# A change to a kernel

A Trainium2 kernel in raw Bass. Each change is traced through the code before it is run; then its result is given, and at the end why.

## The inputs

The reference program's inputs, by name, type and shape:

~~~text
x: float32 [128, 128, 128]
adj: int32 [128, 128, 128]
L0_gnn_W: float32 [128, 128]
L0_gnn_a_1: float32 [128, 1]
L0_gnn_a_2: float32 [128, 1]
L0_gnn_a_12: float32 [128, 128]
L0_gnn_W_1: float32 [128, 128]
L0_gnn_W_2: float32 [128, 128]
L0_ffn_W1: float32 [128, 512]
L0_ffn_b1: float32 [512]
L0_ffn_Wg: float32 [512, 8]
L0_ffn_bg: float32 [8]
L0_ffn_Wd: float32 [8, 512, 128]
L0_ffn_bd: float32 [8, 128]
~~~

## The kernel

This version passes the check below. Parts that the changes do not touch are left out, as marked.

~~~python
from contextlib import ExitStack
import concourse.bass as bass
from concourse import mybir
F32 = mybir.dt.float32
I32 = mybir.dt.int32
BF16 = mybir.dt.bfloat16
# ... lines 7 to 18 stand in the diff
class Group:
    def __init__(self, n, ring):
        self.n, self.ring = n, ring % RING
        self.two = self.ring % 2
def slots(eng, emit, n_groups, depth, peeled):
    looped = (n_groups - peeled) // RING * RING
# ... lines 25 to 31 left out
def back(t, by, n_groups):
    n = t.n - by
    if isinstance(n, int) and not 0 <= n < n_groups:
        return None
    return Group(n, t.ring - by)
def after(eng, sem, g, ago=0, per=1, last=None):
    n = (g.n - ago + 1) * per
    if isinstance(n, int):
        if n <= 0:
            return
        if last is not None:
            n = min(n, last * per)
    eng.wait_ge(sem, n)
def build(nc, x, adj, g_w, g_a1, g_a2, g_a12, g_w1, g_w2, f_w1, f_b1, f_wg, f_bg, f_wd, f_bd, rows, out):
    NB = x.shape[0]
    C = x.shape[2]
    HID = f_w1.shape[1]
    NE = f_wd.shape[0]
    NCH = HID // P
    NG = NB // TPG
    N = TPG * P
    TOKENS = NB * P
    REGION = TOKENS + P
# ... lines 55 to 61 stand in the diff
            return ctx.enter_context(nc.sbuf_tensor(name, shape, dt))
        def sem(name):
            return ctx.enter_context(nc.semaphore(name))
        w_sb, a12_sb = sb("w_sb", [P, C]), sb("a12_sb", [P, C])
        a_sb = sb("a_sb", [P, 2])
        wT, a12T, a12wT = sb("wT", [P, C]), sb("a12T", [P, C]), sb("a12wT", [P, C])
        pair = sb("pair", [P, C])
        uv = sb("uv", [P, 2])
# ... lines 70 to 76 stand in the diff
        ident = sb("ident", [P, P])
        ones_row = sb("ones_row", [1, P])
        before = sb("before", [P, P], BF16)
# ... lines 80 to 82 left out
        first = sb("first", [P, NE])
        carry_i = sb("carry_i", [P, NE], I32)
        carry = sb("carry", [P, NE])
# ... lines 86 to 96 left out
        turn = sb("turn", [1, RING])
        used_spare = [0]
        xb = sb("xb", [P, RING, TPG, C])
        adjb = sb("adjb", [P, 2, TPG, P], I32)
        maskb = sb("maskb", [P, 2, TPG, P])
# ... lines 102 to 110 left out
        lg = sb("lg", [P, 2, TPG, P])
        relu = sb("relu", [P, 2, TPG, P])
        nmax = sb("nmax", [P, 2, TPG])
        pr = sb("pr", [P, 2, TPG, P])
        psumr = sb("psumr", [P, 2, TPG])
        rsum = sb("rsum", [P, 2, TPG])
        pT = sb("pT", [P, 2, N])
        ex = sb("ex", [P, 2, TPG, C])
        rr = sb("rr", [P, 2, TPG, C])
        rowb = sb("rowb", [P, RING, TPG, ROW])
        bn2 = sb("bn2", [P, 2, TPG, 6])
        ve2 = sb("ve2", [P, 2, TPG])
# ... lines 123 to 128 stand in the diff
        ge = sb("ge", [P, 2, TPG, NE])
        gs = sb("gs", [P, 2, TPG])
        hit = sb("hit", [P, 2, TPG, NE])
        hmx = sb("hmx", [P, 2, TPG])
        hot = sb("hot", [P, 2, TPG, NE], BF16)
        pos = sb("pos", [P, 2, TPG, NE])
        pos2 = sb("pos2", [P, 2, TPG, NE])
        dest = sb("dest", [P, 2, TPG])
        desti = sb("desti", [P, RING, TPG], I32)
# ... lines 138 to 149 left out
        row_tab = sb("row_tab", [P, NT], I32)
        wd_tab = sb("wd_tab", [P, NT], I32)
        padf = sb("padf", [P, NE])
        padi = sb("padi", [P, NE], I32)
# ... lines 154 to 159 stand in the diff
        ps_v = ps[:, B_SM, 0:TPG]
        ps_gate = ps[:, B_SM, 64:64 + TPG * NE].rearrange("p (t e) -> p t e", e=NE)
        ps_rank = ps[:, B_SM, 128:128 + TPG * NE].rearrange("p (t e) -> p t e", e=NE)
        ps_tot = ps[:, B_SM, 192:192 + NE]
        def bank(b):
            return ps[:, b, :].rearrange("p (t c) -> p t c", t=TPG)
        w_loaded = sem("w_loaded")
        consts = sem("consts")
        setup_pe, setup_dve = sem("setup_pe"), sem("setup_dve")
        x_in = [sem(f"x_in{i}") for i in range(RING)]
        adj_in = [sem(f"adj_in{i}") for i in range(2)]
        names = ["stats", "var_eps", "rstd_ok", "fn_ok", "fT_ps", "fT_ok", "g_ps", "gT_ok", "f2_ps", "f2_ok", "vcol_ok",
# ... lines 172 to 178 stand in the diff
        pads_sent = sem("pads_sent")
        pad0_sent = sem("pad0_sent")
        tab = sem("tab")
# ... lines 182 to 188 stand in the diff
                eng.wait_ge(s, n)
            if any(not isinstance(n, int) for _, n in waits):
                one = spare[:, used_spare[0]:used_spare[0] + 1]
                used_spare[0] += 1
                if eng.engine == mybir.EngineType.Pool:
                    nc.gpsimd.tensor_tensor(one, half[0:1, 0:1], half[0:1, 0:1], ALU.add)
                else:
                    nc.vector.memset(one, 0.0)
        def plain(eng, wait):
            if wait:
                eng.wait_ge(*wait)
        def of(sem_, g, ago=0, per=1):
            n = (g.n - ago + 1) * per
            return None if isinstance(n, int) and n <= 0 else (sem_, n)
        def landed(sem_, g, per, ago=0):
            if isinstance(g.n, int):
                n = ((g.n - g.two) // 2 + 1 - ago // 2) * 16 * per
                return (sem_, n) if n > 0 else None
            return (sem_, (g.n + (2 - g.two - ago)) * (8 * per))
        block = ctx.enter_context(nc.Block())
        x_g = x.rearrange("(g t) n c -> g n t c", t=TPG)
        adj_g = adj.rearrange("(g t) n m -> g n t m", t=TPG)
        out_rows = out.rearrange("b n c -> (b n) c")
# ... lines 212 to 221 stand in the diff
            sp.dma_start(wd[:].rearrange("p (e h c) -> p e h c", e=NE, h=NCH),
                         f_wd.rearrange("e (h p) c -> p e h c", p=P)).then_inc(w_loaded, 16)
            def load(t):
# ... lines 225 to 227 left out
                after(sp, S["elu_pos"], g, RING)
                sp.dma_start(xb[:, g.ring], x_g[g.n] if isinstance(g.n, int) else
                             x_g[bass.ds(g.n, 1)].rearrange("o n t c -> (o n) t c")).then_inc(x_in[g.ring], 16)
                after(sp, S["mask_ok"], g, 2)
                sp.dma_start(adjb[:, g.two], adj_g[g.n] if isinstance(g.n, int) else
                             adj_g[bass.ds(g.n, 1)].rearrange("o n t c -> (o n) t c")).then_inc(adj_in[g.two], 16)
            slots(sp, load, NG, 0, PEEL1)
            for s in sent:
                sp.wait_ge(s, 16 * TPG * NG // 2)
            sp.wait_ge(pads_sent, 16 * NE)
            sp.wait_ge(pad0_sent, 16)
            sp.wait_ge(tab, 14)
            def load_rows(t):
# ... lines 241 to 247 stand in the diff
            slots(sp, load_rows, NQ, 0, PEEL2)
            for i in range(2):
                sp.wait_ge(out_sent[i], 16 * TPG * NQ // 2)
        @block.gpsimd
        def _(pool):
            nc.gpsimd.memset(ident[:], 0.0).then_inc(consts, 1)
            nc.gpsimd.memset(before[:], 0.0).then_inc(consts, 1)
            nc.gpsimd.memset(ones_bf[:], 1.0).then_inc(consts, 1)
            nc.gpsimd.memset(ones_row[:], 1.0).then_inc(consts, 1)
            nc.gpsimd.memset(half[:], -0.5).then_inc(consts, 1)
            nc.gpsimd.memset(upto[:], 1.0).then_inc(consts, 1)
            nc.gpsimd.memset(padrow[:], 0.0).then_inc(consts, 1)
            nc.gpsimd.iota(first_i[:], pattern=[[-1, NE]], base=NE, channel_multiplier=0).then_inc(consts, 1)
            nc.gpsimd.iota(carry_i[:], pattern=[[REGION, NE]], base=0, channel_multiplier=0).then_inc(consts, 1)
# ... lines 262 to 274 stand in the diff
            nc.gpsimd.tensor_copy(carry[:], carry_i[:]).then_inc(consts, 1)
            nc.gpsimd.tensor_copy(region0[:], carry_i[:]).then_inc(consts, 1)
# ... lines 277 to 291 stand in the diff
                    return
                hold(pool, of(S[stats], g))
# ... lines 294 to 299 stand in the diff
                    return
                hold(pool, of(S["x2_ok"], g), of(S["tok_next"], g, 1))
                nc.gpsimd.tensor_copy(rowb[:, g.ring, :, TOKEN].bitcast(I32), tok[:]).then_inc(S["tok_ok"], 1)
                hold(pool, of(S["tok_ok"], g))
                nc.gpsimd.tensor_scalar(tok[:], tok[:], float(N), None, ALU.add).then_inc(S["tok_next"], 1)
                hold(pool, of(S["desti_ok"], g), of(S["prob_ok"], g), of(S["rstd2_ok"], g),
                     landed(sent[g.two], g, TPG, 2))
                for b in range(TPG):
                    nc.gpsimd.indirect_dma_start(
# ... lines 309 to 320 stand in the diff
                nc.gpsimd.indirect_dma_start(
# ... lines 322 to 344 stand in the diff
            pe.wait_ge(setup_dve, 2)
            nc.tensor.matmul(ps[:, 1, 0:C], a12T[:], wT[:], start=True, stop=True)
            nc.tensor.matmul(ps[:, 1, 256:258], wT[:], a_sb[:], start=True, stop=True)
            nc.tensor.matmul(ps[:, 1, 320:320 + NE], ones_row[:], bg[0:1, :], start=True, stop=True).then_inc(setup_pe, 1)
            pe.wait_ge(setup_dve, 5)
            nc.tensor.matmul(ps[:, 2, 0:C], wT[:], a12wT[:], start=True, stop=True).then_inc(setup_pe, 1)
            pe.wait_ge(setup_dve, 6)
            def t_fT(t):
                g = back(t, 1, NG)
# ... lines 354 to 361 stand in the diff
            def t_g(t):
                g = back(t, 1, NG)
                if g is None:
# ... lines 365 to 370 stand in the diff
                if g is None:
                    return
                after(pe, S["f2_ok"], g, 1)
                after(pe, S["gl_ok"], g, 5)
                for b in range(TPG):
                    f_b = fT[:, g.ring, b * P:(b + 1) * P]
# ... lines 377 to 379 left out
            def t_lg(t):
# ... lines 381 to 385 left out
                for b in range(TPG):
                    m = nc.tensor.matmul(bank(B_L)[:, b, :], gT[:, g.two, b * P:(b + 1) * P],
                                         fT[:, g.ring, b * P:(b + 1) * P], start=True, stop=True)
                m.then_inc(S["lg_ps"], 1)
            def t_pT(t):
                g = back(t, 3, NG)
                if g is None:
# ... lines 393 to 399 stand in the diff
            def t_hout(t):
                g = back(t, 3, NG)
                if g is None:
                    return
                after(pe, S["pT_ok"], g)
                after(pe, S["f2_ok"], g)
                after(pe, S["elu_pos"], g, 1)
                after(pe, S["expm"], g, 1)
                for b in range(TPG):
                    nc.tensor.matmul(bank(B_H)[:, b, :], fT[:, g.ring, b * P:(b + 1) * P], w1g[:], start=True, stop=False)
                    m = nc.tensor.matmul(bank(B_H)[:, b, :], pT[:, g.two, b * P:(b + 1) * P], f2[:, g.ring, b, :],
                                         start=False, stop=True)
                m.then_inc(S["hout_ps"], 1)
            def t_xT(t):
                g = back(t, 5, NG)
                if g is None:
# ... lines 416 to 421 stand in the diff
            def t_hid(t, chunks):
                g = back(t, 5, NG)
                if g is None:
                    return
                after(pe, S["xT_ok"], g)
                for h in chunks:
                    n = g.n * NCH + h - 1
                    if not (isinstance(n, int) and n <= 0):
# ... lines 430 to 447 stand in the diff
                if g is None:
                    return
                after(pe, S["hot_ok"], g)
                after(pe, S["vcol_ok"], g, -5, last=NG)
                for b in range(TPG):
                    nc.tensor.matmul(ps_rank[:, b, :], before[:], hot[:, g.two, b, :], start=True, stop=(b == 0))
                    for a in range(b):
                        nc.tensor.matmul(ps_rank[:, b, :], ones_bf[:], hot[:, g.two, a, :], start=False,
                                         stop=(a == b - 1))
                for b in range(TPG):
# ... lines 458 to 478 stand in the diff
                after(pe, C_["xT"], q, 1)
                for b in range(TPG):
# ... lines 481 to 487 stand in the diff
                for h in chunks:
                    n = q.n * NCH + h - 1
                    if not (isinstance(n, int) and n <= 0):
                        pe.wait_ge(C_["hid"], n)
# ... lines 492 to 498 stand in the diff
                after(pe, C_["out"], q, 2)
                for b in tiles:
                    w = pe.value_load(wd_tab[0:1, bass.ds(q.n * TPG + b, 1)], min_val=0, max_val=NE - 1)
                    nc.tensor.matmul(bank(B_Y + q.two)[:, b, :], ones_row[:], bd[0:1, bass.ds(w * C, C)],
                                     start=True, stop=False)
                    for h in range(NCH):
                        m = nc.tensor.matmul(bank(B_Y + q.two)[:, b, :], chT[:, q.two, h, b * P:(b + 1) * P],
                                             wd[:, bass.ds(w * (NCH * C) + h * C, C)], start=False,
                                             stop=(h == NCH - 1))
                    m.then_inc(C_["y_ps"], 1)
# ... lines 509 to 516 left out
        def _(act):
            act.wait_ge(setup_dve, 6)
            def a_fT(t):
# ... lines 520 to 523 left out
                after(act, S["hout_ps"], g, RING)
                nc.scalar.copy(fT[:, g.ring], ps[:, B_TR, :]).then_inc(S["fT_ok"], 1)
            def a_gT(t):
                g = back(t, 1, NG)
                if g is None:
                    return
# ... lines 530 to 535 stand in the diff
                    return
                after(act, S["lg_ps"], g)
                after(act, S["vcol_ok"], g)
                after(act, S["leaky_ok"], g, 2)
                for b in range(TPG):
                    m = nc.scalar.activation(relu[:, g.two, b, :], bank(B_L)[:, b, :], ACT.Relu,
                                             bias=vcol[:, g.two, b:b + 1], scale=1.0 - SLOPE)
                m.then_inc(S["relu_ok"], 1)
# ... lines 544 to 553 left out
            def a_expm(t):
                g = back(t, 3, NG)
                if g is None:
                    return
                after(act, S["hout_ps"], g)
                after(act, S["x2_ok"], g, 2)
                nc.scalar.activation(ex[:, g.two], bank(B_H), ACT.Exp).then_inc(S["expm"], 1)
            def a_xT(t):
# ... lines 562 to 564 left out
                after(act, S["xT_ps"], g)
                after(act, S["hid_ps"], g, 2, NCH)
                nc.scalar.copy(xT[:, g.two], ps[:, B_TR, :]).then_inc(S["xT_ok"], 1)
            def a_gelu(t, chunks):
# ... lines 569 to 575 stand in the diff
                                         bias=b1f[:, h:h + 1]).then_inc(S["hid_ok"], 1)
            def a_gate(t):
# ... lines 578 to 580 left out
                after(act, S["gd_ok"], g)
                after(act, S["gs_ok"], g, 2)
# ... lines 583 to 599 stand in the diff
                for h in range(NCH):
                    act.wait_ge(C_["hid_ps"], q.n * NCH + (h + 1))
                    nc.scalar.activation(chT[:, q.two, h, :], ps[:, B_HID + h % 2, :], ACT.Gelu,
                                         bias=b1f[:, h:h + 1]).then_inc(C_["hid"], 1)
            slots(act, c_gelu, NQ, DEPTH2, PEEL2)
        @block.vector
        def _(dve):
            V = nc.vector
            dve.wait_ge(setup_pe, 1)
            V.tensor_copy(wT[:], ps[:, 0, 0:P]).then_inc(setup_dve, 1)
            V.tensor_copy(a12T[:], ps[:, 0, P:2 * P]).then_inc(setup_dve, 1)
            dve.wait_ge(setup_pe, 2)
            V.tensor_copy(a12wT[:], ps[:, 1, 0:C]).then_inc(setup_dve, 1)
            V.tensor_copy(uv[:], ps[:, 1, 256:258]).then_inc(setup_dve, 1)
# ... lines 614 to 620 stand in the diff
                    dve.wait_ge(x_in[g.ring], 16 * (g.n // RING + 1))
                else:
                    dve.wait_ge(x_in[g.ring], (g.n + (RING - g.ring)) * (16 // RING))
            def d_stats(t):
# ... lines 625 to 628 left out
                after(dve, S["var_eps"], g, 2)
# ... lines 630 to 635 stand in the diff
                m.then_inc(S["stats"], 1)
# ... lines 637 to 646 left out
            def d_f2(t):
# ... lines 648 to 651 left out
                after(dve, S["relu_ok"], g, 2)
# ... lines 653 to 659 stand in the diff
                after(dve, S["relu_ok"], g)
# ... lines 661 to 670 stand in the diff
            def d_probs(t):
                g = back(t, 3, NG)
                if g is None:
# ... lines 674 to 690 stand in the diff
                    return
                after(dve, S["hout_ps"], g)
                after(dve, S["x2_ok"], g, 2)
                after(dve, S["expm"], g)
# ... lines 695 to 704 stand in the diff
                    return
                after(dve, S["x2_ok"], g)
# ... lines 707 to 712 stand in the diff
                m.then_inc(S["stats2"], 1)
            def d_norm2(t):
# ... lines 715 to 718 left out
                after(dve, S["xT_ps"], g, 2)
                for b in range(TPG):
                    m = V.tensor_scalar(xn2[:, g.two, b, :], rowb[:, g.ring, b, 0:C], rowb[:, g.ring, b, MEAN:MEAN + 1],
                                        rowb[:, g.ring, b, RSTD:RSTD + 1], ALU.subtract, ALU.mult)
# ... lines 723 to 781 stand in the diff
                done[0] += 1
                ins.then_inc(tab, 1)
                dve.wait_ge(tab, done[0])
            dve.wait_ge(S["carried"], NG)
            V.tensor_scalar(padf[:], carry[:], part_f[:, 0:1], None, ALU.add).then_inc(pads_ready, 1)
# ... lines 787 to 803 left out
            def c_norm(t):
# ... lines 805 to 807 left out
                if isinstance(q.n, int):
                    dve.wait_ge(rows_in[q.ring], 16 * TPG * (q.n // RING + 1))
                else:
                    dve.wait_ge(rows_in[q.ring], (q.n + (RING - q.ring)) * (16 * TPG // RING))
                after(dve, C_["xT_ps"], q, 2)
                for b in range(TPG):
                    m = V.tensor_scalar(cxn[:, q.two, b, :], crow[:, q.ring, b, 0:C], crow[:, q.ring, b, MEAN:MEAN + 1],
# ... lines 815 to 833 stand in the diff
                                               ALU.mult, ALU.add)
                m.then_inc(C_["out"], 1)
# ... lines 836 to 839 left out
            slots(dve, slot_c, NQ, DEPTH2, PEEL2)
# ... lines 841 to 858 left out
~~~

## The check

Each version is built for the chip and then run in the instruction-level simulator with its race detector on. The run must end, and the outputs must be finite and agree with the reference within bounds. A version can fail by a data race, a semaphore race, a deadlock, NaN or inf, wrong values, a read of memory that it has not written, or a refusal by the build. The simulator fills memory that was never written with NaN and refuses most reads of bytes that still belong to an earlier tile.

## Change 1, to the kernel above

~~~diff
--- before.py
+++ after.py
@@ -7,12 +7,13 @@
 ALU = mybir.AluOpType
 ACT = mybir.ActivationFunctionType
 AX = mybir.AxisListType
+QUAD = 32
 P = 128
 TPG = 4
 RING = 4
 SLOPE = 0.2
-NEG = 9.0e15
-OPEN = 3.0e38
+NEG = -9.0e15
+OPEN = 1.0e30
 EPS = 1e-5
 ROW = 132
 PROB, TOKEN, MEAN, RSTD = 128, 129, 130, 131
@@ -55,7 +56,7 @@
     NT = TOKENS // P + NE
     NQ = NT // TPG
     DEPTH1, PEEL1 = 6, 8
-    DEPTH2, PEEL2 = 4, 8
+    DEPTH2, PEEL2 = 3, 8
     ctx = ExitStack()
     with ctx:
         def sb(name, shape, dt=F32):
@@ -70,7 +71,8 @@
         w1g, w2g = sb("w1g", [P, C]), sb("w2g", [P, C])
         w1f = sb("w1f", [P, HID])
         b1f = sb("b1f", [P, NCH])
-        wg = sb("wg", [P, NCH, NE])
+        wg = sb("wg", [P, NCH, QUAD])
+        pick = sb("pick", [P, NE])
         bg = sb("bg", [P, NE])
         wd = sb("wd", [P, NE * NCH * C])
         bd = sb("bd", [1, NE * C])
@@ -123,6 +125,7 @@
         xn2 = sb("xn2", [P, 2, TPG, C])
         xT = sb("xT", [P, 2, N])
         hT = sb("hT", [P, 2, NCH, N])
+        gS = sb("gS", [P, 2, N])
         gl = sb("gl", [P, 2, TPG, NE])
         gmx = sb("gmx", [P, 2, TPG])
         gd = sb("gd", [P, 2, TPG, NE])
@@ -154,6 +157,7 @@
         crow = rowb
         cxn, cxT, chT = xn2, xT, hT
         cout = xb
+        ctok = desti
         ps = ctx.enter_context(nc.psum_tensor("ps", [P, 8, 512], F32))
         B_TR, B_G, B_L, B_F2, B_SM, B_H, B_HID = 0, 1, 2, 3, 4, 5, 6
         B_Y = 2
@@ -172,7 +176,7 @@
                  "lg_ps", "relu_ok", "mask_ok", "masked", "leaky_ok", "nmax_ok", "probs", "rsum_ok", "probs_n", "pT_ps", "pT_ok",
                  "hout_ps", "expm", "elu_neg", "elu_pos", "x2_ok", "bn_ok", "bn2_ok",
                  "stats2", "var_eps2", "rstd2_ok", "xn_ok", "xT_ps", "xT_ok", "hid_ps", "hid_ok",
-                 "gate_ps", "gl_ok", "gmx_ok", "gd_ok", "gate_exp", "gs_ok", "prob_ok", "hit0", "hit1", "hmx_ok", "hot_ok",
+                 "gcol_ps", "gS_ok", "gate_ps", "gl_ok", "gmx_ok", "gd_ok", "gate_exp", "gs_ok", "prob_ok", "hit0", "hit1", "hmx_ok", "hot_ok",
                  "rank_ps", "pos_ok", "tok_ok", "tok_next", "carried", "pos_hot", "dest_ok", "desti_ok"]
         S = {n: sem(n) for n in names}
         sent = [sem(f"sent{i}") for i in range(2)]
@@ -182,7 +186,7 @@
         pads_ready = sem("pads_ready")
         rows_in = [sem(f"rows_in{i}") for i in range(RING)]
         out_sent = [sem(f"out_sent{i}") for i in range(2)]
-        C_ = {n: sem("c_" + n) for n in ["xn", "xT_ps", "xT", "hid_ps", "hid", "y_ps", "out", "turn"]}
+        C_ = {n: sem("c_" + n) for n in ["xn", "xT_ps", "xT", "hid_ps", "hid", "y_ps", "out", "turn", "ids"]}
         def hold(eng, *waits):
             waits = [w for w in waits if w]
             for s, n in waits:
@@ -212,10 +216,11 @@
         N_LOADS = 14
         @block.sync
         def _(sp):
+            sp.wait_ge(consts, 28)
             for dst, src in ((w_sb[:], g_w), (a12_sb[:], g_a12), (a_sb[:, 0:1], g_a1), (a_sb[:, 1:2], g_a2),
                              (w1g[:], g_w1), (w2g[:], g_w2), (w1f[:], f_w1),
                              (b1f[:], f_b1.rearrange("(h p) -> p h", p=P)),
-                             (wg[:], f_wg.rearrange("(h p) e -> p h e", p=P)),
+                             (wg[:, :, 0:NE], f_wg.rearrange("(h p) e -> p h e", p=P)),
                              (bg[0:1, :], f_bg.rearrange("(o e) -> o e", o=1)),
                              (bd[:], f_bd.rearrange("(o e) c -> o (e c)", o=1))):
                 sp.dma_start(dst, src, allow_slow_non_contiguous=True).then_inc(w_loaded, 16)
@@ -241,7 +246,7 @@
                 q = back(t, 0, NQ)
                 if q is None:
                     return
-                plain(sp, landed(out_sent[q.two], q, TPG, RING))
+                after(sp, C_["out"], q, RING)
                 for b in range(TPG):
                     r = sp.value_load(row_tab[0:1, bass.ds(q.n * TPG + b, 1)], min_val=0, max_val=NE * REGION)
                     sp.dma_start(crow[:, q.ring, b, :], rows[bass.ds(r, P), :]).then_inc(rows_in[q.ring], 16)
@@ -262,13 +267,19 @@
             nc.gpsimd.iota(part_i[:], pattern=[[0, 1]], base=0, channel_multiplier=1).then_inc(consts, 1)
             nc.gpsimd.iota(tile_i[:], pattern=[[1, NT]], base=0, channel_multiplier=0).then_inc(consts, 1)
             nc.gpsimd.iota(tok_i[:], pattern=[[P, TPG]], base=0, channel_multiplier=1).then_inc(consts, 1)
-            pool.wait_ge(consts, 12)
+            nc.gpsimd.memset(wg[:], 0.0).then_inc(consts, 1)
+            nc.gpsimd.memset(pick[:], 0.0).then_inc(consts, 1)
+            pool.wait_ge(consts, 14)
             nc.gpsimd.affine_select(out=ident[:], in_=ident[:], compare_op=ALU.not_equal, fill=1.0, base=0,
                                     pattern=[[-1, P]], channel_multiplier=1).then_inc(consts, 1)
             nc.gpsimd.affine_select(out=before[:], in_=before[:], compare_op=ALU.is_ge, fill=1.0, base=0,
                                     pattern=[[-1, P]], channel_multiplier=1).then_inc(consts, 1)
             nc.gpsimd.affine_select(out=upto[:], in_=upto[:], compare_op=ALU.is_ge, fill=0.0, base=0,
                                     pattern=[[1, NE], [-1, NE]], channel_multiplier=0).then_inc(consts, 1)
+            for h in range(NCH):
+                pool.wait_ge(consts, 17 + h)
+                nc.gpsimd.affine_select(out=pick[:], in_=pick[:], compare_op=ALU.not_equal, fill=1.0,
+                                        base=-QUAD * h, pattern=[[-1, NE]], channel_multiplier=1).then_inc(consts, 1)
             nc.gpsimd.iota(padrow[:, TOKEN:TOKEN + 1].bitcast(I32), pattern=[[0, 1]], base=TOKENS,
                            channel_multiplier=0).then_inc(consts, 1)
             nc.gpsimd.tensor_copy(first[:], first_i[:]).then_inc(consts, 1)
@@ -277,15 +288,8 @@
             nc.gpsimd.tensor_copy(part_f[:], part_i[:]).then_inc(consts, 1)
             nc.gpsimd.tensor_copy(tile_no[:], tile_i[:]).then_inc(consts, 1)
             nc.gpsimd.tensor_copy(tok[:], tok_i[:]).then_inc(consts, 1)
-            pool.wait_ge(consts, 22)
+            pool.wait_ge(consts, 28)
             pool.dma_start(rows[NE * REGION:NE * REGION + P, :], padrow[:]).then_inc(pad0_sent, 16)
-            def mask(t):
-                g = back(t, 1, NG)
-                if g is None:
-                    return
-                hold(pool, landed(adj_in[g.two], g, 1), of(S["masked"], g, 2))
-                nc.gpsimd.tensor_scalar(maskb[:, g.two], adjb[:, g.two], 0, OPEN, ALU.is_gt,
-                                        ALU.mult).then_inc(S["mask_ok"], 1)
             def power(t, by, stats, var_eps, ve_, var_of, out_of, done, used):
                 g = back(t, by, NG)
                 if g is None:
@@ -294,6 +298,15 @@
                 nc.gpsimd.tensor_scalar(ve_[:, g.two], var_of(g), EPS, None, ALU.add).then_inc(S[var_eps], 1)
                 hold(pool, of(S[var_eps], g), of(S[used], g, 2))
                 nc.gpsimd.tensor_tensor(out_of(g), ve_[:, g.two], half[:], ALU.pow).then_inc(S[done], 1)
+            def add(t):
+                g = back(t, 3, NG)
+                if g is None:
+                    return
+                after(pool, S["elu_pos"], g)
+                after(pool, S["elu_neg"], g)
+                plain(pool, landed(sent[g.two], g, TPG, RING))
+                nc.gpsimd.tensor_tensor(rowb[:, g.ring, :, 0:C], ex[:, g.two], rr[:, g.two],
+                                        ALU.add).then_inc(S["x2_ok"], 1)
             def send(t):
                 g = back(t, 6, NG)
                 if g is None:
@@ -309,12 +322,12 @@
                         rows[:, :], bass.IndirectOffsetOnAxis(desti[:, g.ring, b:b + 1], 0), rowb[:, g.ring, b, :], None,
                         bounds_check=NE * REGION - 1, oob_is_err=False).then_inc(sent[g.two], 16)
             def slot(t):
-                mask(t)
                 power(t, 0, "stats", "var_eps", ve, lambda g: mv[:, g.two, :, 1],
                       lambda g: rstd[:, g.two], "rstd_ok", "fn_ok")
                 power(t, 4, "stats2", "var_eps2", ve2, lambda g: rowb[:, g.ring, :, RSTD],
                       lambda g: rowb[:, g.ring, :, RSTD], "rstd2_ok", "xn_ok")
                 send(t)
+                add(t)
             slots(pool, slot, NG, DEPTH1, PEEL1)
             pool.wait_ge(pads_ready, 2)
             for e in range(NE):
@@ -322,23 +335,24 @@
                     rows[:, :], bass.IndirectOffsetOnAxis(padi[:, e:e + 1], 0), padrow[:], None,
                     bounds_check=NE * REGION - 1, oob_is_err=False).then_inc(pads_sent, 16)
             def send_out(t):
-                q = back(t, 4, NQ)
+                q = back(t, 3, NQ)
                 if q is None:
                     return
                 plain(pool, of(C_["out"], q))
+                plain(pool, of(C_["ids"], q))
                 plain(pool, landed(out_sent[q.two], q, TPG, 2))
                 nc.gpsimd.tensor_tensor(turn[:, q.ring:q.ring + 1], half[0:1, 0:1], half[0:1, 0:1],
                                         ALU.add).then_inc(C_["turn"], 1)
                 for b in range(TPG):
                     nc.gpsimd.indirect_dma_start(
                         out_rows[:, :],
-                        bass.IndirectOffsetOnAxis(crow[:, q.ring, b, TOKEN:TOKEN + 1].bitcast(I32), 0),
+                        bass.IndirectOffsetOnAxis(ctok[:, q.ring, b:b + 1], 0),
                         cout[:, q.ring, b, :], None,
                         bounds_check=TOKENS - 1, oob_is_err=False).then_inc(out_sent[q.two], 16)
             slots(pool, send_out, NQ, DEPTH2, PEEL2)
         @block.tensor
         def _(pe):
-            pe.wait_ge(consts, 22)
+            pe.wait_ge(consts, 28)
             pe.wait_ge(w_loaded, 16 * 12)
             nc.tensor.transpose(ps[:, 0, 0:P], w_sb[:], ident[:])
             nc.tensor.transpose(ps[:, 0, P:2 * P], a12_sb[:], ident[:]).then_inc(setup_pe, 1)
@@ -354,8 +368,8 @@
                 if g is None:
                     return
                 after(pe, S["fn_ok"], g)
-                after(pe, S["xT_ok"], g, 4)
-                after(pe, S["pT_ok"], g, 3)
+                after(pe, S["fT_ok"], g, 1)
+                after(pe, S["pT_ok"], g, 2)
                 for b in range(TPG):
                     m = nc.tensor.transpose(bank(B_TR)[:, b, :], fn[:, g.two, b, :], ident[:])
                 m.then_inc(S["fT_ps"], 1)
@@ -365,6 +379,7 @@
                     return
                 after(pe, S["fT_ok"], g)
                 after(pe, S["gT_ok"], g, 1)
+                after(pe, S["gS_ok"], g, 5)
                 nc.tensor.matmul(ps[:, B_G, :], pair[:], fT[:, g.ring], start=True, stop=True).then_inc(S["g_ps"], 1)
             def t_f2(t):
                 g = back(t, 1, NG)
@@ -393,7 +408,7 @@
                     return
                 after(pe, S["probs_n"], g)
                 after(pe, S["xT_ok"], g, 2)
-                after(pe, S["fT_ok"], g, -2, last=NG)
+                after(pe, S["fT_ok"], g, -1, last=NG)
                 for b in range(TPG):
                     m = nc.tensor.transpose(bank(B_TR)[:, b, :], pr[:, g.two, b, :], ident[:])
                 m.then_inc(S["pT_ps"], 1)
@@ -416,6 +431,7 @@
                     return
                 after(pe, S["xn_ok"], g)
                 after(pe, S["pT_ok"], g, -1, last=NG)
+                after(pe, S["fT_ok"], g, -3, last=NG)
                 for b in range(TPG):
                     m = nc.tensor.transpose(bank(B_TR)[:, b, :], xn2[:, g.two, b, :], ident[:])
                 m.then_inc(S["xT_ps"], 1)
@@ -430,18 +446,28 @@
                         pe.wait_ge(S["hid_ok"], n)
                     nc.tensor.matmul(ps[:, B_HID + h % 2, :], w1f[:, h * P:(h + 1) * P], xT[:, g.two],
                                      start=True, stop=True).then_inc(S["hid_ps"], 1)
+            def t_gcol(t):
+                g = back(t, 5, NG)
+                if g is None:
+                    return
+                after(pe, S["hid_ok"], g, 0, NCH)
+                after(pe, S["gT_ok"], g, -4, last=NG)
+                after(pe, S["gS_ok"], g, 1)
+                for h in range(NCH):
+                    m = nc.tensor.matmul(ps[QUAD * h:QUAD * (h + 1), B_G, :], wg[:, h, :], hT[:, g.two, h, :],
+                                         start=True, stop=True)
+                m.then_inc(S["gcol_ps"], 1)
             def t_gate(t):
-                g = back(t, 5, NG)
-                if g is None:
-                    return
-                after(pe, S["hid_ok"], g, 0, NCH)
+                g = back(t, 6, NG)
+                if g is None:
+                    return
+                after(pe, S["gS_ok"], g)
                 after(pe, S["pos_ok"], g, 1)
                 after(pe, S["carried"], g, 1)
                 after(pe, S["vcol_ok"], g, -4, last=NG)
                 for b in range(TPG):
-                    for h in range(NCH):
-                        m = nc.tensor.matmul(ps_gate[:, b, :], hT[:, g.two, h, b * P:(b + 1) * P], wg[:, h, :],
-                                             start=(h == 0), stop=(h == NCH - 1))
+                    m = nc.tensor.matmul(ps_gate[:, b, :], gS[:, g.two, b * P:(b + 1) * P], pick[:],
+                                         start=True, stop=True)
                 m.then_inc(S["gate_ps"], 1)
             def t_rank(t):
                 g = back(t, 6, NG)
@@ -458,21 +484,24 @@
                     m = nc.tensor.matmul(ps_tot, ones_bf[:], hot[:, g.two, b, :], start=(b == 0), stop=(b == TPG - 1))
                 m.then_inc(S["rank_ps"], 1)
             def slot(t):
+                t_gate(t)
                 t_xT(t)
                 t_lg(t)
-                t_hid(t, (0, 1))
+                t_pT(t)
+                t_hid(t, (0,))
                 t_fT(t)
+                t_hid(t, (1,))
                 t_g(t)
-                t_pT(t)
-                t_hid(t, (2, 3))
+                t_hid(t, (2,))
+                t_hout(t)
+                t_hid(t, (3,))
                 t_f2(t)
-                t_hout(t)
                 t_rank(t)
-                t_gate(t)
+                t_gcol(t)
             slots(pe, slot, NG, DEPTH1, PEEL1)
             pe.wait_ge(tab, 14)
             def c_xT(t):
-                q = back(t, 1, NQ)
+                q = back(t, 0, NQ)
                 if q is None:
                     return
                 after(pe, C_["xn"], q)
@@ -481,7 +510,7 @@
                     m = nc.tensor.transpose(bank(B_TR)[:, b, :], cxn[:, q.two, b, :], ident[:])
                 m.then_inc(C_["xT_ps"], 1)
             def c_hid(t, chunks):
-                q = back(t, 2, NQ)
+                q = back(t, 1, NQ)
                 if q is None:
                     return
                 after(pe, C_["xT"], q)
@@ -492,7 +521,7 @@
                     nc.tensor.matmul(ps[:, B_HID + h % 2, :], w1f[:, h * P:(h + 1) * P], cxT[:, q.two],
                                      start=True, stop=True).then_inc(C_["hid_ps"], 1)
             def c_y(t, tiles):
-                q = back(t, 3, NQ)
+                q = back(t, 2, NQ)
                 if q is None:
                     return
                 after(pe, C_["hid"], q, 0, NCH)
@@ -530,6 +559,28 @@
                 after(act, S["g_ps"], g)
                 after(act, S["lg_ps"], g, 2)
                 nc.scalar.activation(gT[:, g.two], ps[:, B_G, :], ACT.Identity, bias=uv[:, 0:1]).then_inc(S["gT_ok"], 1)
+            def a_mask(t):
+                g = back(t, 1, NG)
+                if g is None:
+                    return
+                plain(act, landed(adj_in[g.two], g, 1))
+                after(act, S["masked"], g, 2)
+                nc.scalar.activation(maskb[:, g.two], adjb[:, g.two], ACT.Copy, bias=-OPEN,
+                                     scale=2.0 * OPEN).then_inc(S["mask_ok"], 1)
+            def a_pT(t):
+                g = back(t, 3, NG)
+                if g is None:
+                    return
+                after(act, S["pT_ps"], g)
+                after(act, S["hout_ps"], g, 2)
+                nc.scalar.copy(pT[:, g.two], ps[:, B_TR, :]).then_inc(S["pT_ok"], 1)
+            def a_gS(t):
+                g = back(t, 5, NG)
+                if g is None:
+                    return
+                after(act, S["gcol_ps"], g)
+                after(act, S["gate_ps"], g, 2)
+                nc.scalar.copy(gS[:, g.two], ps[:, B_G, :]).then_inc(S["gS_ok"], 1)
             def a_relu(t):
                 g = back(t, 2, NG)
                 if g is None:
@@ -569,7 +620,7 @@
                 g = back(t, 5, NG)
                 if g is None:
                     return
-                after(act, S["gate_ps"], g, 2)
+                after(act, S["gcol_ps"], g, 2)
                 for h in chunks:
                     act.wait_ge(S["hid_ps"], g.n * NCH + (h + 1))
                     nc.scalar.activation(hT[:, g.two, h, :], ps[:, B_HID + h % 2, :], ACT.Gelu,
@@ -583,17 +634,21 @@
                 nc.scalar.activation(ge[:, g.two], gd[:, g.two], ACT.Exp).then_inc(S["gate_exp"], 1)
             def slot(t):
                 a_xT(t)
+                a_relu(t)
+                a_pT(t)
                 a_gelu(t, (0,))
                 a_fT(t)
-                a_relu(t)
-                a_gelu(t, (1, 2, 3))
+                a_gelu(t, (1,))
                 a_gT(t)
+                a_gelu(t, (2, 3))
+                a_mask(t)
+                a_expm(t)
                 a_exp(t)
                 a_gate(t)
-                a_expm(t)
+                a_gS(t)
             slots(act, slot, NG, DEPTH1, PEEL1)
             def c_gelu(t):
-                q = back(t, 2, NQ)
+                q = back(t, 1, NQ)
                 if q is None:
                     return
                 after(act, C_["y_ps"], q, 2, TPG)
@@ -614,7 +669,7 @@
             V.tensor_copy(bg[:], ps[:, 1, 320:320 + NE]).then_inc(setup_dve, 1)
             dve.wait_ge(setup_pe, 3)
             V.tensor_copy(pair[:], ps[:, 2, 0:C]).then_inc(setup_dve, 1)
-            dve.wait_ge(consts, 22)
+            dve.wait_ge(consts, 28)
             dve.wait_ge(setup_dve, 6)
             def x_ready(g):
                 if isinstance(g.n, int):
@@ -630,6 +685,10 @@
                 for b in range(TPG):
                     m = V.bn_stats(bn[:, g.two, b, :], xb[:, g.ring, b, :])
                 m.then_inc(S["bn_ok"], 1)
+            def d_aggr(t):
+                g = back(t, 0, NG)
+                if g is None:
+                    return
                 hold(dve, of(S["bn_ok"], g))
                 for b in range(TPG):
                     m = V.bn_aggr(mv[:, g.two, b, :], bn[:, g.two, b, :])
@@ -653,7 +712,7 @@
                 V.tensor_scalar(vcol[:, g.two], ps_v, 1.0 - SLOPE, None, ALU.mult).then_inc(S["vcol_ok"], 1)
                 after(dve, S["hout_ps"], g, RING)
                 V.tensor_copy(f2[:, g.ring], bank(B_F2)).then_inc(S["f2_ok"], 1)
-            def d_mask(t):
+            def d_leaky(t):
                 g = back(t, 2, NG)
                 if g is None:
                     return
@@ -661,10 +720,18 @@
                 after(dve, S["probs"], g, 2, TPG)
                 V.scalar_tensor_tensor(lg[:, g.two], bank(B_L), SLOPE, relu[:, g.two], ALU.mult,
                                        ALU.add).then_inc(S["leaky_ok"], 1)
+            def d_mask(t):
+                g = back(t, 2, NG)
+                if g is None:
+                    return
                 after(dve, S["leaky_ok"], g)
                 after(dve, S["mask_ok"], g)
-                V.scalar_tensor_tensor(lg[:, g.two], maskb[:, g.two], NEG, lg[:, g.two], ALU.subtract,
+                V.scalar_tensor_tensor(lg[:, g.two], maskb[:, g.two], NEG, lg[:, g.two], ALU.max,
                                        ALU.min).then_inc(S["masked"], 1)
+            def d_max(t):
+                g = back(t, 2, NG)
+                if g is None:
+                    return
                 after(dve, S["masked"], g)
                 after(dve, S["probs"], g, 2, TPG)
                 V.tensor_reduce(nmax[:, g.two], lg[:, g.two], AX.X, ALU.max, negate=True).then_inc(S["nmax_ok"], 1)
@@ -674,17 +741,13 @@
                     return
                 after(dve, S["probs"], g, 0, TPG)
                 V.reciprocal(rsum[:, g.two], psumr[:, g.two]).then_inc(S["rsum_ok"], 1)
+            def d_probs_n(t):
+                g = back(t, 3, NG)
+                if g is None:
+                    return
                 after(dve, S["rsum_ok"], g)
-                for b in range(TPG):
-                    m = V.tensor_scalar(pr[:, g.two, b, :], pr[:, g.two, b, :], rsum[:, g.two, b:b + 1], None, ALU.mult)
-                m.then_inc(S["probs_n"], 1)
-            def d_pT(t):
-                g = back(t, 3, NG)
-                if g is None:
-                    return
-                after(dve, S["pT_ps"], g)
-                after(dve, S["hout_ps"], g, 2)
-                V.tensor_copy(pT[:, g.two], ps[:, B_TR, :]).then_inc(S["pT_ok"], 1)
+                V.tensor_tensor(pr[:, g.two], pr[:, g.two], rsum[:, g.two].unsqueeze(2).to_broadcast([P, TPG, P]),
+                                ALU.mult).then_inc(S["probs_n"], 1)
             def d_elu(t):
                 g = back(t, 3, NG)
                 if g is None:
@@ -695,10 +758,6 @@
                 V.scalar_tensor_tensor(rr[:, g.two], bank(B_H), 0.0, xb[:, g.ring], ALU.max,
                                        ALU.add).then_inc(S["elu_pos"], 1)
                 V.tensor_scalar(ex[:, g.two], ex[:, g.two], 1.0, -1.0, ALU.min, ALU.add).then_inc(S["elu_neg"], 1)
-                after(dve, S["elu_pos"], g)
-                after(dve, S["elu_neg"], g)
-                plain(dve, landed(sent[g.two], g, TPG, RING))
-                V.tensor_tensor(rowb[:, g.ring, :, 0:C], ex[:, g.two], rr[:, g.two], ALU.add).then_inc(S["x2_ok"], 1)
             def d_stats2(t):
                 g = back(t, 4, NG)
                 if g is None:
@@ -707,6 +766,10 @@
                 for b in range(TPG):
                     m = V.bn_stats(bn2[:, g.two, b, :], rowb[:, g.ring, b, 0:C])
                 m.then_inc(S["bn2_ok"], 1)
+            def d_aggr2(t):
+                g = back(t, 4, NG)
+                if g is None:
+                    return
                 hold(dve, of(S["bn2_ok"], g), of(S["var_eps2"], g, 2))
                 for b in range(TPG):
                     m = V.bn_aggr(rowb[:, g.ring, b, MEAN:MEAN + 2], bn2[:, g.two, b, :])
@@ -723,59 +786,89 @@
                 m.then_inc(S["xn_ok"], 1)
             def wide(v):
                 return v.unsqueeze(2).to_broadcast([P, TPG, NE])
-            def d_gate(t):
+            def d_gate(t, k):
                 g = back(t, 6, NG)
                 if g is None:
                     return
-                after(dve, S["gate_ps"], g)
-                V.tensor_tensor(gl[:, g.two], ps_gate, bg[:].unsqueeze(1).to_broadcast([P, TPG, NE]),
-                                ALU.add).then_inc(S["gl_ok"], 1)
-                after(dve, S["gl_ok"], g)
-                V.tensor_reduce(gmx[:, g.two], gl[:, g.two], AX.X, ALU.max).then_inc(S["gmx_ok"], 1)
-                after(dve, S["gmx_ok"], g)
-                after(dve, S["gate_exp"], g, 2)
-                V.tensor_tensor(gd[:, g.two], gl[:, g.two], wide(gmx[:, g.two]), ALU.subtract).then_inc(S["gd_ok"], 1)
-                V.tensor_tensor(hit[:, g.two], gl[:, g.two], wide(gmx[:, g.two]), ALU.is_equal).then_inc(S["hit0"], 1)
-                after(dve, S["hit0"], g)
-                V.tensor_tensor(hit[:, g.two], hit[:, g.two], first[:].unsqueeze(1).to_broadcast([P, TPG, NE]),
-                                ALU.mult).then_inc(S["hit1"], 1)
-                after(dve, S["hit1"], g)
-                V.tensor_reduce(hmx[:, g.two], hit[:, g.two], AX.X, ALU.max).then_inc(S["hmx_ok"], 1)
-                after(dve, S["hmx_ok"], g)
-                after(dve, S["rank_ps"], g, 2)
-                V.tensor_tensor(hot[:, g.two], hit[:, g.two], wide(hmx[:, g.two]), ALU.is_equal).then_inc(S["hot_ok"], 1)
-            def d_route(t):
+                if k == 0:
+                    after(dve, S["gate_ps"], g)
+                    V.tensor_tensor(gl[:, g.two], ps_gate, bg[:].unsqueeze(1).to_broadcast([P, TPG, NE]),
+                                    ALU.add).then_inc(S["gl_ok"], 1)
+                if k == 1:
+                    after(dve, S["gl_ok"], g)
+                    V.tensor_reduce(gmx[:, g.two], gl[:, g.two], AX.X, ALU.max).then_inc(S["gmx_ok"], 1)
+                if k == 2:
+                    after(dve, S["gmx_ok"], g)
+                    after(dve, S["gate_exp"], g, 2)
+                    V.tensor_tensor(gd[:, g.two], gl[:, g.two], wide(gmx[:, g.two]), ALU.subtract).then_inc(S["gd_ok"], 1)
+                    V.tensor_tensor(hit[:, g.two], gl[:, g.two], wide(gmx[:, g.two]), ALU.is_equal).then_inc(S["hit0"], 1)
+                if k == 3:
+                    after(dve, S["hit0"], g)
+                    V.tensor_tensor(hit[:, g.two], hit[:, g.two], first[:].unsqueeze(1).to_broadcast([P, TPG, NE]),
+                                    ALU.mult).then_inc(S["hit1"], 1)
+                if k == 4:
+                    after(dve, S["hit1"], g)
+                    V.tensor_reduce(hmx[:, g.two], hit[:, g.two], AX.X, ALU.max).then_inc(S["hmx_ok"], 1)
+                if k == 5:
+                    after(dve, S["hmx_ok"], g)
+                    after(dve, S["rank_ps"], g, 2)
+                    V.tensor_tensor(hot[:, g.two], hit[:, g.two], wide(hmx[:, g.two]),
+                                    ALU.is_equal).then_inc(S["hot_ok"], 1)
+            def d_prob(t, k):
                 g = back(t, 6, NG)
                 if g is None:
                     return
-                after(dve, S["gate_exp"], g)
-                V.tensor_reduce(gs[:, g.two], ge[:, g.two], AX.X, ALU.add).then_inc(S["gs_ok"], 1)
-                after(dve, S["gs_ok"], g)
-                V.reciprocal(rowb[:, g.ring, :, PROB], gs[:, g.two]).then_inc(S["prob_ok"], 1)
-                after(dve, S["rank_ps"], g)
-                if not (isinstance(g.n, int) and g.n == 0):
+                if k == 0:
+                    after(dve, S["gate_exp"], g)
+                    V.tensor_reduce(gs[:, g.two], ge[:, g.two], AX.X, ALU.add).then_inc(S["gs_ok"], 1)
+                if k == 1:
+                    after(dve, S["gs_ok"], g)
+                    V.reciprocal(rowb[:, g.ring, :, PROB], gs[:, g.two]).then_inc(S["prob_ok"], 1)
+            def d_route(t, k):
+                g = back(t, 6, NG)
+                if g is None:
+                    return
+                if k == 0:
+                    after(dve, S["rank_ps"], g)
                     after(dve, S["carried"], g, 1)
-                V.tensor_tensor(pos[:, g.two], ps_rank, carry[:].unsqueeze(1).to_broadcast([P, TPG, NE]),
-                                ALU.add).then_inc(S["pos_ok"], 1)
-                after(dve, S["pos_ok"], g)
-                V.tensor_tensor(carry[:], ps_tot, carry[:], ALU.add).then_inc(S["carried"], 1)
-                V.tensor_tensor(pos2[:, g.two], pos[:, g.two], hot[:, g.two], ALU.mult).then_inc(S["pos_hot"], 1)
-                after(dve, S["pos_hot"], g)
-                V.tensor_reduce(dest[:, g.two], pos2[:, g.two], AX.X, ALU.add).then_inc(S["dest_ok"], 1)
-                after(dve, S["dest_ok"], g)
-                V.tensor_copy(desti[:, g.ring], dest[:, g.two]).then_inc(S["desti_ok"], 1)
+                    V.tensor_tensor(pos[:, g.two], ps_rank, carry[:].unsqueeze(1).to_broadcast([P, TPG, NE]),
+                                    ALU.add).then_inc(S["pos_ok"], 1)
+                if k == 1:
+                    after(dve, S["pos_ok"], g)
+                    V.tensor_tensor(carry[:], ps_tot, carry[:], ALU.add).then_inc(S["carried"], 1)
+                    V.tensor_tensor(pos2[:, g.two], pos[:, g.two], hot[:, g.two], ALU.mult).then_inc(S["pos_hot"], 1)
+                if k == 2:
+                    after(dve, S["pos_hot"], g)
+                    V.tensor_reduce(dest[:, g.two], pos2[:, g.two], AX.X, ALU.add).then_inc(S["dest_ok"], 1)
+                if k == 3:
+                    after(dve, S["dest_ok"], g)
+                    V.tensor_copy(desti[:, g.ring], dest[:, g.two]).then_inc(S["desti_ok"], 1)
             def slot(t):
+                d_probs(t)
                 d_norm2(t)
+                d_gate(t, 0)
+                d_probs_n(t)
+                d_gate(t, 1)
                 d_norm(t)
-                d_gate(t)
-                d_probs(t)
+                d_gate(t, 2)
+                d_leaky(t)
+                d_gate(t, 3)
                 d_stats(t)
-                d_pT(t)
+                d_gate(t, 4)
                 d_mask(t)
+                d_aggr(t)
+                d_gate(t, 5)
+                d_max(t)
+                d_stats2(t)
+                d_prob(t, 0)
+                d_aggr2(t)
+                d_prob(t, 1)
+                d_elu(t)
                 d_f2(t)
-                d_route(t)
-                d_stats2(t)
-                d_elu(t)
+                d_route(t, 0)
+                d_route(t, 1)
+                d_route(t, 2)
+                d_route(t, 3)
             slots(dve, slot, NG, DEPTH1, PEEL1)
             done = [0]
             def step(ins):
@@ -815,19 +908,20 @@
                                         crow[:, q.ring, b, RSTD:RSTD + 1], ALU.subtract, ALU.mult)
                 m.then_inc(C_["xn"], 1)
             def c_xT(t):
-                q = back(t, 1, NQ)
+                q = back(t, 0, NQ)
                 if q is None:
                     return
                 after(dve, C_["xT_ps"], q)
                 after(dve, C_["hid_ps"], q, 2, NCH)
                 V.tensor_copy(cxT[:, q.two], ps[:, B_TR, :]).then_inc(C_["xT"], 1)
             def c_out(t):
-                q = back(t, 3, NQ)
+                q = back(t, 2, NQ)
                 if q is None:
                     return
                 plain(dve, landed(out_sent[q.two], q, TPG, RING))
                 plain(dve, of(C_["turn"], q, RING))
                 after(dve, C_["y_ps"], q, 0, TPG)
+                V.tensor_copy(ctok[:, q.ring], crow[:, q.ring, :, TOKEN].bitcast(I32)).then_inc(C_["ids"], 1)
                 for b in range(TPG):
                     m = V.scalar_tensor_tensor(cout[:, q.ring, b, :], bank(B_Y + q.two)[:, b, :],
                                                crow[:, q.ring, b, PROB:PROB + 1], crow[:, q.ring, b, 0:C],
~~~

### Trace

1. The diff, hunk by hunk.
- Constants: QUAD=32, NEG=-9e15, OPEN=1e30; DEPTH2 goes 4 to 3.
- Buffers: `wg` widens to 32 columns per chunk; `pick` and `gS` are new; `ctok` aliases `desti`.
- Semaphores: `gcol_ps`, `gS_ok`, `ids` are new.
- SP: waits `consts` 28; loads `wg[:, :, 0:NE]`; `load_rows` waits `C_["out"]` instead of `out_sent`.
- Pool: two memsets, NCH selects, count 28; `mask` leaves, `add` arrives; `send_out` moves to back 3 and indexes with `ctok`.
- PE: new B_TR waits, `t_gcol` into B_G, `t_gate` at back 6, new slot order; phase 2 is one slot earlier.
- ACT: `a_mask`, `a_pT`, `a_gS`, new order.
- DVE: chains are split and interleaved; the broadcast multiply makes `probs_n`; the x2 add leaves; `c_out` writes `ctok`.

2. Does `consts` reach 28? Seven memsets plus five iotas make 12, `wg` and `pick` 14, three selects 17, four selects 21 (hid chunks 0 to 3 imply NCH=4), the padrow iota 22, six copies 28. The waits `17 + h` before each `pick` select are 17, 18, 19, 20, each covering the previous in-place select. SP waits 28 before the `wg` load, so the memset precedes the DMA; Pool needs nothing from SP for these. The counts agree.

3. Gate arithmetic. The select tests `-32h + p - j`, so `pick[32h+j, j]` = 1. `t_gcol` writes quadrant h of B_G with `wg[:, h, :]` as lhsT [128,32] and 512 columns, exactly one bank. Columns NE..31 of `wg` are zero, so all 128 partitions of B_G are written. `gS` times `pick` then sums the four chunks into `ps_gate`. `start=True` on four quadrants is safe: the Trainium skill's PSUM page says the clear covers the bank times the quadrants written, and that output partitions 0/32/64/96 pick the column tile. Legal, and algebraically the old gate.

4. B_G ordering, slot t. `t_g` (group t-1) waits `gT_ok` t-2 and `gS_ok` t-6, the group whose gcol ran in slot t-1. `t_gcol` (t-5) waits `gT_ok` group t-1 and `gS_ok` t-6. In the drain `last=NG` caps the wait at NG. Both directions are closed. `hT` reuse: gelu waits `gcol_ps` g-2. `gS` reuse: `a_gS` waits `gate_ps` g-2.

5. B_TR now gets xT(t-5), pT(t-3), fT(t-1), all read by ACT. xT waits `pT_ok` t-4 and `fT_ok` t-2; pT waits `xT_ok` t-5 and `fT_ok` t-2; fT waits `pT_ok` t-3 and `fT_ok` t-2. Is xT(NG-1) in slot NG+4 unguarded, since slot NG+3 has no pT? xT(NG-2) was read under `xT_ok`, and `t_hid` in slot NG+3 waits `after(pe, S["xT_ok"], g)` on that group before the next xT. Does fT lose its `xT_ok` wait? Whenever xT and fT both run, pT between them waits `xT_ok` g-2, the same group. Covered.

6. B_SM. `t_gate` (t-6) waits `pos_ok` and `carried` t-7 and `vcol_ok` t-2. `t_f2` (t-1) waits `gl_ok` g-5 = t-6 and `f2_ok` t-2. `t_rank` waits `hot_ok` t-6 and `vcol_ok` t-1. Every DVE read of the bank is followed by a wait before the next PE write. Rank's accumulation is uninterrupted in PE order.

7. Mask on ACT. adj 1 gives 2e30-1e30 = 1e30, adj 0 gives -1e30. Then max with -9e15, min with lg: a masked entry is -9e15, an open one lg. Finite, and the same meaning as before. `adj_in` is waited by `plain`, `maskb` reuse by `masked` g-2; SP reloads `adjb` only after `mask_ok` g-2. Copy with immediate scale and bias is an affine the Trainium skill's ScalarE page describes.

8. x2 on Pool. `add` (t-3) waits `elu_pos`, `elu_neg` and `sent` for group g-4. Does overwriting `rowb[ring]` race `d_norm2(g-4)` on DVE? Pool's `send(g-4)` waited `prob_ok`, which DVE issues after that norm2, and the DMA has landed. `ex` and `rr` rewrites wait `x2_ok` g-2 in `a_expm` and `d_elu`. `d_stats2` waits `x2_ok` g. `rowb` MEAN and PROB writes follow `x2_ok` on DVE, so they inherit the landed send.

9. Deadlock, phase 1. DVE opens with probs(t-3). The body of `a_exp` is left out; `d_max` feeding groups t-2 is consistent with exp at t-2, so probs(t-3) needs the exp done by ACT in slot t-1. Then norm2 uses rstd2 from Pool slot t-1, gate 0 uses PE's first entry. PE pT waits probs_n, fourth on DVE. hid 2 waits gelu 0, ahead of everything needing it; hid 3 waits gelu 1, after fT. hout needs pT_ok, expm and elu of t-4. ACT's exp(t-2) needs d_max, before `d_prob` asks for `gate_exp`, which ACT gives next. `d_stats2` needs x2(t-4), from Pool slot t-1 after send(t-7), whose `desti` ended DVE slot t-1. Pool power 0 needs aggr(t), power 4 aggr2(t-4), send desti(t-6), all in DVE slot t without needing Pool's later entries. No cycle in the printed lines.

10. Phase 2. Backs are norm 0, xT 0, hid and gelu 1, y and out 2, send 3; DEPTH2=3 covers them. c_hid(t-1) needs cxT from slot t-1; c_y(t-2) needs gelu from slot t-1; c_out(t-2) follows c_y. The order inside DVE's `slot_c` is left out; c_norm must precede c_xT there, and this cannot be checked.

11. `load_rows` at q waits `out` of q-4. Does the old scatter still read `crow`? It now reads `ctok` and `cout`; the token copy precedes the `out` increment on the in-order DVE queue. `ctok` rewrite waits `landed(out_sent, RING)`; Pool waits `ids`. First `ctok` write: phase 1 sends of `desti` ended before SP issued any row load, and DVE waited `rows_in`. The `rows_in` counts cannot run ahead, as `out(q-4)` follows its wait.

12. Remaining. `rsum` broadcast along the last axis is an ordinary tensor_tensor. Removed holds only shrink use of `spare`. SBUF growth is about 4.5 KiB; the printed large buffers total near 100 KiB, far from the limit. `carried` for group 0 is skipped by `n <= 0`.

13. Weighing. No printed line leaves an access unordered or unwritten. The riskiest new access is Pool's write of `rowb`, closed by `plain(pool, landed(sent[g.two], g, TPG, RING))`. The residual risk is a hang from unprinted order in `slot_c` or `a_exp`. The forecast is a pass.

Verdict before the run: it passes the check (chance of passing: 80 in 100).

### Result

The version passed the check.

## Why change 1 passed

A near version deadlocked:

~~~text
DeadlockException: Deadlock detected!
simulate(): machine quiescent with 35 timeline(s) still parked — deadlock:
  core 0 I-1172: parked on SemWait { wait: SyncWait { sync_type: semaphore, id: 167, ant_name: Some("desti_ok"), wait_mode: sem_ge_imm, wait_value: Some(1), wait_reg: None }, receive_overhead_ns: 8 }
  core 0 I-2128: parked on SemWait { wait: SyncWait { sync_type: semaphore, id: 120, ant_name: Some("vcol_ok"), wait_mode: sem_ge_imm, wait_value: Some(6), wait_reg: None }, receive_overhead_ns: 29 }
  core 0 I-6083: parked on SemWait { wait: SyncWait { sync_type: semaphore, id: 147, ant_name: Some("gcol_ps"), wait_mode: sem_ge_imm, wait_value: 
~~~

From that version to this one:

~~~diff
--- before.py
+++ after.py
@@ -865,6 +865,6 @@
                 d_prob(t, 1)
                 d_elu(t)
+                d_f2(t)
                 d_route(t, 0)
-                d_f2(t)
                 d_route(t, 1)
                 d_route(t, 2)
~~~

The easiest place to break was the DVE slot order around `d_f2(t)` and `d_route(t, 0)`. In slot t, PE's `t_rank` handles group t-6 and waits `after(pe, S["vcol_ok"], g, -5, last=NG)`. That is `vcol_ok` at 5+1 = 6 for group 0, so group t-1's `vcol` must be out. `d_f2` produces it in the same slot t. `d_route(t, 0)` waits `rank_ps`, which `t_rank` gives. The rule comes from the code: `d_f2` must precede the first route step on the DVE queue. This version writes `d_f2(t)` and then `d_route(t, 0)`, as the passing kernel did before the chain was split.

The near version has the two lines the other way round. In slot 6, DVE would wait in `d_route(t, 0)` for group 0's `rank_ps`, while PE waits for the sixth `vcol_ok`, which only the `d_f2` behind it can give. The message shows I-2128 parked on `vcol_ok` at 6. It also shows `desti_ok` at 1, likely Pool's `send` of group 0, and `gcol_ps`, likely `a_gS`, since `t_gcol` follows `t_rank` on PE. The DVE wait on `rank_ps` is not in the part of the message printed.

On a chip. No chip run of this version is shown, and a pass in the simulator leaves that open.

The trace in hindsight. The forecast was right, but step 9 decided it with a gap. It walks probs_n, hout, gelu, exp and the Pool edges, and concludes "No cycle in the printed lines". It never follows `rank_ps` to `d_route(t, 0)`, nor `t_rank`'s `vcol_ok` wait to `d_f2`. Step 6 had stated that wait correctly ("`vcol_ok` t-1") but used it only for the order of PSUM accesses. That edge holds here because `d_f2` stands first. Steps 9 and 10 rested on left-out lines, the body of `a_exp` and the order in `slot_c`; the pass settles that neither hangs in the simulator.

To carry over. When a chain on one in-order queue is split and interleaved with other stages, take each cross-engine wait of the partner engine that names a later group (a negative `ago`). Check that its producer stands ahead of the instruction that waits for that partner.
